# A change to a kernel

A Trainium2 kernel in raw Bass. Each change is traced through the code before it is run; then its result is given, and at the end why.

## The inputs

From the reference program:

~~~python
kernel_name = 'mk_gnn_preln_d4_gnn_r8_5f2e17'
~~~

The reference program's inputs, by name, type and shape:

~~~text
x: float32 [12500, 48]
src: int32 [412500]
dst: int32 [412500]
edge_attr_48: float32 [412500, 48]
edge_type_8: int32 [412500]
edge_weight: float32 [412500]
edge_weight1: float32 [412500, 1]
L1_gnn_eps: float32 [1]
L2_gnn_w: float32 [48, 48]
L2_gnn_b: float32 [48]
L3_gnn_weight1: float32 [8, 48, 48]
L3_gnn_weight2: float32 [8, 48, 48]
L3_gnn_bias1: float32 [48]
L3_gnn_bias2: float32 [48]
~~~

## The kernel

This version passes the check below. Parts that the changes do not touch are left out, as marked.

~~~python
import concourse.bass as bass
from concourse import mybir
from contextlib import ExitStack
F32 = mybir.dt.float32
I32 = mybir.dt.int32
ALU = mybir.AluOpType
ACT = mybir.ActivationFunctionType
AXX = mybir.AxisListType.X
N = 12500
D = 48
E = 412500
RELS = 8
LAYERS = 4
P = 128
J = 9
SB = P * J
NSB = E // SB
SLOTS = 2
ITERS = NSB // SLOTS
TAIL = E - NSB * SB
assert NSB == ITERS * SLOTS and 0 < TAIL <= P
CHUNKS = [(c, min(P, NSB - c)) for c in range(0, NSB, P)]
NC = len(CHUNKS)
W = 64
W_SHIFT = 6
MAX_WINDOWS = (N - 1) // W + 1
ACC_COLS = N + W
NP = 125
NI = N // NP
GI = 20
GROUPS = NI // GI
BANK = 512
PER_BANK = GI // 2
# ... lines 34 to 44 stand in the diff
        def sb(name, shape, dt=F32):
            return ctx.enter_context(nc.sbuf_tensor(name, shape, dt))
        def sem(name):
            return ctx.enter_context(nc.semaphore(name))
        accbuf = sb("accbuf", [P, ACC_COLS])
        x = sb("x", [P, NI * D])
        h = sb("h", [P, NI * D])
        src_tab = sb("src_tab", [P, NSB, J], I32)
        row3_tab = sb("row3_tab", [P, NSB, J], I32)
# ... lines 54 to 57 left out
        onehot = sb("onehot", [P, SLOTS, J, W])
        square = onehot[:].rearrange("p q j w -> p (q j w)")[:, 0:GI * D]
        x_onehot = sb("x_onehot", [P, J, W])
        x_rel = sb("x_rel", [P, J])
        gath = sb("gath", [P, SLOTS, J, D])
        msg = sb("msg", [P, SLOTS, J, D])
# ... lines 64 to 84 stand in the diff
        t_row3 = sb("t_row3", [P, 1], I32)
        t_rel = sb("t_rel", [P, 1])
        t_w = sb("t_w", [P, 1])
        t_w1 = sb("t_w1", [P, 1])
        t_dst_i = sb("t_dst_i", [1, P], I32)
        t_dst = sb("t_dst", [1, P])
        t_minmax = sb("t_minmax", [1, 3])
        t_gath = sb("t_gath", [P, D])
        t_msg = sb("t_msg", [P, D])
# ... lines 94 to 108 stand in the diff
        table_v = table.rearrange("(p i) f -> p (i f)", p=NP)
        table3_v = table3.rearrange("(p i r) f -> p (i r f)", p=NP, r=RELS)
        x_v = x_in.rearrange("(p i) f -> p (i f)", p=NP)
        out_v = out.rearrange("(p i) f -> p (i f)", p=NP)
# ... lines 113 to 122 stand in the diff
        tail_rel_turned = sem("tail_rel_turned")
        span_ready, tail_windows = sem("span_ready"), sem("tail_windows")
        windows_ready = sem("windows_ready")
        dve_chain = sem("dve_chain")
        dve_passed = sem("dve_passed")
# ... lines 128 to 132 left out
        msg_made = [sem(f"msg_made{n}") for n in range(LAYERS)]
        relu_made = sem("relu_made")
        agg_done = [sem(f"agg_done{n}") for n in range(LAYERS)]
        acc_added = [sem(f"acc_added{n}") for n in range(LAYERS)]
        attr_in = [sem(f"attr_in{q}") for q in range(SLOTS)]
        layer_summed = sem("layer_summed")
# ... lines 139 to 145 stand in the diff
        table_written = [sem(f"table_written{n}") for n in range(LAYERS)]
        hT_turned, hT_out = sem("hT_turned"), sem("hT_out")
        h1_done, h1_out = sem("h1_done"), sem("h1_out")
# ... lines 149 to 155 stand in the diff
        ACT_UNITS = 4 * NC * (J // JG)
        def unit_out(eng, u):
            if u < ACT_UNITS:
                eng.wait_ge(turned_out_a, u + 1)
            else:
# ... lines 161 to 166 stand in the diff
        block = ctx.enter_context(nc.Block())
        @block.sync
        def _(sp):
            def load_edges(key, flat):
# ... lines 171 to 179 stand in the diff
            sp.dma_start(t_src[0:TAIL, :], src[t0:E].rearrange("(p a) -> p a", a=1)).then_inc(tail_loaded, 16)
            sp.dma_start(t_type[0:TAIL, :], edge_type[t0:E].rearrange("(p a) -> p a", a=1)).then_inc(tail_loaded, 16)
            sp.dma_start(t_w[0:TAIL, :], edge_weight[t0:E].rearrange("(p a) -> p a", a=1)).then_inc(tail_loaded, 16)
            sp.dma_start(t_w1[0:TAIL, :], edge_weight1[t0:E, :]).then_inc(tail_loaded, 16)
            sp.dma_start(t_dst_i[0:1, 0:TAIL], dst[t0:E].rearrange("(a p) -> a p", a=1)).then_inc(tail_loaded, 16)
            sp.dma_start(t_attr[0:TAIL, :], edge_attr[t0:E, :]).then_inc(tail_loaded, 16)
            load_edges("w1", edge_weight1.rearrange("e a -> (e a)"))
            load_edges("type", edge_type)
            sp.dma_start(eps1[0:NP, :], eps.rearrange("(p a) -> p a", a=1).to_broadcast([NP, 1])).then_inc(small_loaded, 16)
# ... lines 189 to 201 stand in the diff
                    for p0, p1 in SPLITS:
                        c0, c1 = g * GI * D, (g + 1) * GI * D
                        sp.dma_start(table_v[p0:p1, c0:c1], h[p0:p1, c0:c1]).then_inc(table_written[n], 16)
# ... lines 205 to 209 left out
            with sp.Fori(0, ITERS - 1) as i:
                for q in range(SLOTS):
                    sp.wait_ge(msg_made[1], i * SLOTS + (q + 1))
                    s = (i + 1) * SLOTS + q
                    sp.dma_start(attr[:, q], attr_v[bass.ds(s, 1)].rearrange("s p j f -> (s p) j f")).then_inc(attr_in[q], 16)
# ... lines 215 to 221 stand in the diff
            for g in range(GROUPS):
                sp.wait_ge(out_ready, g + 1)
                for p0, p1 in SPLITS:
                    c0, c1 = g * GI * D, (g + 1) * GI * D
                    sp.dma_start(out_v[p0:p1, c0:c1], x[p0:p1, c0:c1]).then_inc(out_stored, 16)
            sp.wait_ge(out_stored, 16 * GROUPS * len(SPLITS))
# ... lines 228 to 247 stand in the diff
                        pool.wait_ge(tail_loaded, 16 * 6)
                    else:
                        pool.wait_ge(msg_made[n - 1], NSB + 1)
                t_rows = t_row3 if n == 3 else t_src
# ... lines 252 to 262 left out
        def _(act):
            tabs = {"src": src_tab, "dst": rel_tab, "w": w_tab, "w1": w1_tab}
            def edge_units(k0, k1):
                for u in range(k0, k1):
                    key, c, j0 = UNITS[u]
                    s0, n = CHUNKS[c]
                    act.wait_ge(turned, u + 1)
# ... lines 270 to 298 stand in the diff
                        load_idx(n, tab, i + 1, q)
                        if n == 1:
                            nc.scalar.activation(msg[:, q], msg[:, q], ACT.Relu).then_inc(relu_made, 1)
                if n == 1:
                    for q in range(SLOTS):
                        act.wait_ge(msg_made[n], (ITERS - 1) * SLOTS + q + 1)
# ... lines 305 to 338 stand in the diff
            chain = [0]
            def link(ins):
                chain[0] += 1
                ins.then_inc(dve_chain, 1)
# ... lines 343 to 369 stand in the diff
                dve.wait_ge(nodes_turned, k + 1)
                xg = group(x, g).rearrange("p (b i) f -> p b i f", b=2)
                pg = group_psum(k).rearrange("p b (i f) -> p b i f", f=D)
                if n < 2:
                    return nc.vector.tensor_tensor(xg, pg, xg, ALU.add)
                bias = (bias_l2 if n == 2 else bias_l3)[0:NP, :].unsqueeze(1).unsqueeze(1).to_broadcast([NP, 2, PER_BANK, D])
                hg = group(h, g).rearrange("p (b i) f -> p b i f", b=2)
# ... lines 377 to 394 stand in the diff
                else:
                    nc.vector.tensor_tensor(to, rows, weight, ALU.mult).then_inc(msg_made[n], 1)
            def further_windows(base, extra, rel, x_rel_v, x_onehot_v):
                with dve.If(extra > 0):
                    with dve.Fori(1, extra + 1) as k:
# ... lines 400 to 409 left out
                        at = nc.s_assert_within(
                            base + kk * W, 0, N - 1,
                            skip_runtime_bounds_check_because="a window starts at or below the highest dst")
                        v = accbuf[0:D, bass.ds(at, W)]
                        nc.vector.tensor_tensor(v, ps[0:D, B_EXTRA, 0:W], v, ALU.add).then_inc(xw_added, 1)
                        dve.wait_ge(xw_added, n_extra).then_inc(dve_passed, 1)
# ... lines 416 to 431 stand in the diff
                        s = i * SLOTS + q
                        dve.wait_ge(gathered[n][q], i * (16 * J) + 16 * J)
                        if n == 1:
# ... lines 435 to 437 left out
                    for q in range(SLOTS):
                        s = i * SLOTS + q
                        base = dve.value_load(win[0:1, bass.ds(s, 1), 0:1].rearrange("p s a -> p (s a)"), min_val=0, max_val=N - 1)
# ... lines 441 to 452 left out
                base = dve.value_load(win[0:1, NSB, 0:1], min_val=0, max_val=N - 1)
                extra = dve.value_load(win[0:1, NSB, 1:2], min_val=0, max_val=MAX_WINDOWS - 1)
                dve.wait_ge(agg_done[n], NSB + 1)
                v = accbuf[0:D, bass.ds(base, W)]
                nc.vector.tensor_tensor(v, ps[0:D, B_AGG, 0:W], v, ALU.add).then_inc(acc_added[n], 1)
# ... lines 458 to 485 stand in the diff
            link(nc.vector.tensor_reduce(t_minmax[:, 1:2], t_dst[:, 0:TAIL], AXX, ALU.max))
            nc.vector.tensor_scalar(t_dst[:, 0:TAIL], t_dst[:, 0:TAIL], t_minmax[:, 0:1], None,
                                    ALU.subtract).then_inc(tail_windows, 1)
            link(nc.vector.tensor_tensor(t_minmax[:, 2:3], t_minmax[:, 1:2], t_minmax[:, 0:1], ALU.subtract))
# ... lines 490 to 537 stand in the diff
        @block.tensor
        def _(pe):
            n_extra = pe.alloc_register("pe_extra")
            pe.reg_mov(n_extra, 0)
            def edge_units(u0, u1):
                for u in range(u0, u1):
                    key, c, j0 = UNITS[u]
                    s0, n = CHUNKS[c]
                    v = {"src": s_src, "dst": s_dst, "w": s_w, "w1": s_w1, "type": s_type}[key]
                    v = v[0:n, c, :].rearrange("s (p j) -> s p j", j=J)
                    if u >= 4:
                        unit_out(pe, u - 4)
                    for j in range(JG):
                        last = nc.tensor.transpose(ps[:, B_GROUP + u % 4, j * P:j * P + n], v[:, :, j0 + j], ident[0:n, 0:n])
                    last.then_inc(turned, 1)
            per = NC * (J // JG)
# ... lines 554 to 559 left out
            edge_units(2 * per, 3 * per)
            for b, col in ((B_AGG, dmin), (B_AGG + 1, dmax)):
                for c, (s0, n) in enumerate(CHUNKS):
                    last = nc.tensor.transpose(ps[0:1, b, s0:s0 + n], col[0:n, c:c + 1], ident[0:n, 0:n])
# ... lines 564 to 576 stand in the diff
                    with pe.Fori(0, extra) as k:
                        pe.reg_add(n_extra, n_extra, 1)
                        pe.wait_ge(xw_onehot, n_extra)
                        for j in range(nj):
                            last = nc.tensor.matmul(ps[0:D, B_EXTRA, 0:W], m[:, j, :], x_onehot_v[:, j, :],
                                                    start=(j == 0), stop=(j == nj - 1))
                        last.then_inc(xw_agg, 1)
            def layer(n):
                ready = relu_made if n == 1 else msg_made[n]
                with pe.Fori(0, ITERS) as i:
                    for q in range(SLOTS):
# ... lines 588 to 590 left out
                        for j in range(J):
                            last = nc.tensor.matmul(ps[0:D, B_AGG + q, 0:W], msg[:, q, j, :], onehot[:, q, j, :],
# ... lines 593 to 596 left out
                pe.wait_ge(onehot_made[n], NSB + 1)
                pe.wait_ge(ready, NSB + 1)
                nc.tensor.matmul(ps[0:D, B_AGG, 0:W], t_msg[0:TAIL, :], t_onehot[0:TAIL, :], start=True,
                                 stop=True).then_inc(agg_done[n], 1)
# ... lines 601 to 610 stand in the diff
                        pe.wait_ge(out_ready, g - 1)
                    elif n < 3 and k >= 2:
                        pe.wait_ge(x_updated, k - 1)
                    to = group_psum(k).rearrange("p b (i f) -> p b i f", f=D)
                    for t in range(GI):
                        v = accbuf[0:D, 0:N].rearrange("f (p i) -> f p i", i=NI)[:, :, g * GI + t]
                        to_t = to[:, t // PER_BANK, t % PER_BANK, :]
                        if n == 2:
                            last = nc.tensor.matmul(to_t, v, w2m[:], start=True, stop=True)
                        else:
                            last = nc.tensor.transpose(to_t, v, ident[0:D, 0:D])
# ... lines 622 to 656 stand in the diff
    import numpy as _np
    import concourse.bacc as _bacc
    from concourse import mybir as _mybir
# ... lines 660 to 670 left out
~~~

## The check

Each version is built for the chip and then run in the instruction-level simulator with its race detector on. The run must end, and the outputs must be finite and agree with the reference within bounds. A version can fail by a data race, a semaphore race, a deadlock, NaN or inf, wrong values, a read of memory that it has not written, or a refusal by the build. The simulator fills memory that was never written with NaN and refuses most reads of bytes that still belong to an earlier tile.

## Change 1, to the kernel above

~~~diff
--- before.py
+++ after.py
@@ -34,11 +34,17 @@
 SPLITS = [(0, 112), (112, NP)]
 LN_EPS = 1e-5
 CI = 4
-CN = CI * NP
+NPAIR = CI // 2
+CN = NPAIR * NP
 NCHUNK = NI // CI
-PAIRS = RELS // 2
 D2 = 2 * D
-B_AGG, B_EXTRA, B_GROUP, B_HT = 0, 2, 3, 7
+HALVES = 2
+RG = RELS // 2
+RH = RELS // HALVES
+LAG_VAR, LAG_H = 2, 3
+STATS = 4
+B_AGG, B_EXTRA, B_GROUP, B_HT = 0, 2, 3, (2, 7)
+IOTA_AT = BANK - W
 def gnn(nc, x_in, src, dst, edge_attr, edge_type, edge_weight, edge_weight1, eps, w_l2, b_l2,
         weight1, weight2, bias1, bias2, out):
     with ExitStack() as ctx:
@@ -64,21 +70,20 @@
         attr = sb("attr", [P, SLOTS, J, D])
         idx = sb("idx", [P, SLOTS, J], I32)
         ident = sb("ident", [P, P])
-        iota_i = sb("iota_i", [P, W], I32)
-        iota = sb("iota", [P, W])
-        start_i = sb("start_i", [P, MAX_WINDOWS], I32)
+        ints = msg[:].rearrange("p q j f -> p (q j f)").bitcast(I32)
+        start_i, iota_i = ints[:, 0:MAX_WINDOWS], ints[:, MAX_WINDOWS:MAX_WINDOWS + W]
+        span = ints[0:1, MAX_WINDOWS + W:MAX_WINDOWS + W + NSB + 1]
         start = sb("start", [P, MAX_WINDOWS])
         dmin = sb("dmin", [P, NC])
         dmax = sb("dmax", [P, NC])
         win = sb("win", [1, NSB + 1, 2], I32)
-        span = sb("span", [1, NSB + 1], I32)
-        stat = sb("stat", [P, 4, 2, GI])
+        stat = sb("stat", [P, 4, STATS, GI])
         eps1 = sb("eps1", [P, 1])
         w2m = sb("w2m", [D, D])
         bias_l2 = sb("bias_l2", [P, D])
         bias_l3 = sb("bias_l3", [P, D])
-        w1s = sb("w1s", [D, RELS, D])
-        w2s = sb("w2s", [D2, PAIRS, D2])
+        w1d = sb("w1d", [D2, RELS, D2])
+        w2d = sb("w2d", [D2, RELS, D2])
         bias_h1 = sb("bias_h1", [D2, 1])
         t_src = sb("t_src", [P, 1], I32)
         t_type = sb("t_type", [P, 1], I32)
@@ -94,15 +99,17 @@
         t_attr = sb("t_attr", [P, D])
         t_onehot = sb("t_onehot", [P, W])
         ps = ctx.enter_context(nc.psum_tensor("ps", [P, 8, BANK], F32))
+        iota = ps[:, B_EXTRA, IOTA_AT:BANK]
+        zero = start[:, 0:1]
         def staged(buf, k):
             return buf[:, k * NC * SB:(k + 1) * NC * SB].rearrange("s (c e) -> s c e", c=NC)
         s_src, s_dst, s_w = (staged(accbuf, k) for k in range(3))
         s_w1, s_type = (scratch[:, k, :].rearrange("s (c e) -> s c e", c=NC) for k in range(2))
         s_src_i, s_dst_i, s_type_i = (a.bitcast(I32) for a in (s_src, s_dst, s_type))
-        hT = accbuf[0:D, 0:2 * CN].rearrange("p (b n) -> p b n", b=2)
+        hT = accbuf[0:D2, 0:2 * CN].rearrange("p (b n) -> p b n", b=2)
         o = 2 * CN
-        h1T = accbuf[0:D2, o:o + 2 * PAIRS * CN].rearrange("p (b r n) -> p b r n", b=2, r=PAIRS)
-        o += 2 * PAIRS * CN
+        h1T = accbuf[0:D2, o:o + 2 * RELS * CN].rearrange("p (b g n) -> p b g n", b=2, g=RG)
+        o += 2 * RELS * CN
         rows3 = accbuf[0:NP, o:o + 2 * CI * RELS * D].rearrange("p (b n) -> p b n", b=2)
         table = nc.dram_tensor("table", [N, D], F32, kind="Internal").ap()
         table3 = nc.dram_tensor("table3", [N * RELS, D], F32, kind="Internal").ap()
@@ -113,10 +120,13 @@
         attr_v = edge_attr[0:NSB * SB, :].rearrange("(s p j) f -> s p j f", p=P, j=J)
         sources = {"src": s_src_i, "dst": s_dst_i, "w": s_w, "type": s_type_i, "w1": s_w1}
         edges_in = {k: sem(f"edges_in_{k}") for k in sources}
-        x_loaded, small_loaded, tail_loaded = sem("x_loaded"), sem("small_loaded"), sem("tail_loaded")
-        w2_zeroed, ident_zeroed, ident_made = sem("w2_zeroed"), sem("ident_zeroed"), sem("ident_made")
+        x_loaded = [sem("x_loaded_first"), sem("x_loaded_rest")]
+        small_loaded, tail_loaded = sem("small_loaded"), sem("tail_loaded")
+        weights_zeroed, ident_zeroed, ident_made = sem("weights_zeroed"), sem("ident_zeroed"), sem("ident_made")
         iota_made, starts_made = sem("iota_made"), sem("starts_made")
         as_float = {k: sem(f"as_float_{k}") for k in ("src", "dst", "type")}
+        consts_made = sem("consts_made")
+        acc_zeroed = sem("acc_zeroed")
         turned = sem("turned")
         turned_out_a, turned_out_v = sem("turned_out_a"), sem("turned_out_v")
         windows_turned, windows_out = sem("windows_turned"), sem("windows_out")
@@ -139,7 +149,7 @@
         xw_shifted, xw_onehot, xw_agg, xw_added = (sem(f"xw_{k}") for k in ("shifted", "onehot", "agg", "added"))
         nodes_turned = sem("nodes_turned")
         x_updated = sem("x_updated")
-        centered, squared = sem("centered"), sem("squared")
+        mean_ready, centered, squared = sem("mean_ready"), sem("centered"), sem("squared")
         square_used = sem("square_used")
         var_ready, dev_ready = sem("var_ready"), sem("dev_ready")
         h_ready = sem("h_ready")
@@ -149,7 +159,7 @@
         rows3_done, rows3_out = sem("rows3_done"), sem("rows3_out")
         rows3_stored = [sem(f"rows3_stored{b}") for b in range(2)]
         out_ready, out_stored = sem("out_ready"), sem("out_stored")
-        SMALL = 6
+        SMALL = 10
         JG = 3
         ORDER = ["src", "dst", "w", "w1", "type"]
         UNITS = [(k, c, j0) for k in ORDER for c in range(NC) for j0 in range(0, J, JG)]
@@ -161,6 +171,11 @@
                 eng.wait_ge(turned_out_v, u - ACT_UNITS + 1)
         def group(buf, g):
             return buf[0:NP, g * GI * D:(g + 1) * GI * D].rearrange("p (i f) -> p i f", f=D)
+        PER_GROUP = GI // CI
+        def rows_before_step(t):
+            return max(0, PER_GROUP * (t - LAG_H) - 2)
+        def relu_before_step(t):
+            return max(0, PER_GROUP * (t - LAG_H) - 1)
         def group_psum(n):
             b = B_GROUP + 2 * (n % 2)
             return ps[0:NP, b:b + 2, 0:PER_BANK * D]
@@ -171,9 +186,11 @@
                 v = flat[0:NSB * SB].rearrange("(s e) -> s e", e=SB)
                 for c, (s0, n) in enumerate(CHUNKS):
                     sp.dma_start(sources[key][0:n, c, :], v[s0:s0 + n, :]).then_inc(edges_in[key], 16)
-            load_edges("src", src)
-            for p0, p1 in SPLITS:
-                sp.dma_start(x[p0:p1, :], x_v[p0:p1, :]).then_inc(x_loaded, 16)
+            for k, (c0, c1) in enumerate(((0, GI * D), (GI * D, NI * D))):
+                for p0, p1 in SPLITS:
+                    sp.dma_start(x[p0:p1, c0:c1], x_v[p0:p1, c0:c1]).then_inc(x_loaded[k], 16)
+                if k == 0:
+                    load_edges("src", src)
             load_edges("dst", dst)
             load_edges("w", edge_weight)
             t0 = NSB * SB
@@ -189,13 +206,13 @@
             sp.dma_start(w2m[:], w_l2).then_inc(small_loaded, 16)
             sp.dma_start(bias_l2[0:NP, :], b_l2.rearrange("(a f) -> a f", a=1).to_broadcast([NP, D])).then_inc(small_loaded, 16)
             sp.dma_start(bias_l3[0:NP, :], bias2.rearrange("(a f) -> a f", a=1).to_broadcast([NP, D])).then_inc(small_loaded, 16)
-            sp.dma_start(w1s[:], weight1.rearrange("r i j -> i r j")).then_inc(small_loaded, 16)
             for k in range(2):
                 sp.dma_start(bias_h1[k * D:(k + 1) * D, :], bias1.rearrange("(p a) -> p a", a=1)).then_inc(small_loaded, 16)
-            sp.wait_ge(w2_zeroed, 1)
-            w2v = weight2.rearrange("(q k) i j -> k i q j", k=2)
-            for k in range(2):
-                sp.dma_start(w2s[k * D:(k + 1) * D, :, k * D:(k + 1) * D], w2v[k]).then_inc(small_loaded, 16)
+            sp.wait_ge(weights_zeroed, 2)
+            for to, of in ((w1d, weight1), (w2d, weight2)):
+                for k in range(2):
+                    sp.dma_start(to[k * D:(k + 1) * D, :, k * D:(k + 1) * D],
+                                 of.rearrange("r i j -> i r j")).then_inc(small_loaded, 16)
             def store_table(n):
                 for g in range(GROUPS):
                     sp.wait_ge(h_ready, n * GROUPS + g + 1)
@@ -215,7 +232,7 @@
             sp.wait_ge(layer_summed, 2)
             store_table(2)
             for c in range(NCHUNK):
-                sp.wait_ge(rows3_out, (c + 1) * CI)
+                sp.wait_ge(rows3_out, (c + 1) * NPAIR * HALVES)
                 w = CI * RELS * D
                 for p0, p1 in SPLITS:
                     sp.dma_start(table3_v[p0:p1, c * w:(c + 1) * w], rows3[p0:p1, c % 2, :]).then_inc(rows3_stored[c % 2], 16)
@@ -228,20 +245,29 @@
         @block.gpsimd
         def _(pool):
             nc.gpsimd.memset(ident[:], 0.0).then_inc(ident_zeroed, 1)
-            nc.gpsimd.memset(w2s[:], 0.0).then_inc(w2_zeroed, 1)
-            nc.gpsimd.iota(iota_i[:], pattern=[[1, W]], base=0, channel_multiplier=0).then_inc(iota_made, 1)
-            nc.gpsimd.iota(start_i[:], pattern=[[W, MAX_WINDOWS]], base=0, channel_multiplier=0).then_inc(starts_made, 1)
+            nc.gpsimd.memset(w1d[:], 0.0).then_inc(weights_zeroed, 1)
+            nc.gpsimd.memset(w2d[:], 0.0).then_inc(weights_zeroed, 1)
+            nc.gpsimd.iota(iota_i, pattern=[[1, W]], base=0, channel_multiplier=0).then_inc(iota_made, 1)
+            nc.gpsimd.iota(start_i, pattern=[[W, MAX_WINDOWS]], base=0, channel_multiplier=0).then_inc(starts_made, 1)
             pool.wait_ge(ident_zeroed, 1)
             nc.gpsimd.affine_select(out=ident[:], in_=ident[:], compare_op=ALU.not_equal, fill=1.0, base=0,
                                     pattern=[[-1, P]], channel_multiplier=1).then_inc(ident_made, 1)
             for n in range(LAYERS):
                 rows = table3 if n == 3 else table
+                for g in range(GROUPS):
+                    k = n * GROUPS + g
+                    pool.wait_ge(mean_ready, k + 1)
+                    nc.gpsimd.tensor_tensor(group(h, g), group(x, g),
+                                            stat[0:NP, 0, k % STATS, :].unsqueeze(2).to_broadcast([NP, GI, D]),
+                                            ALU.add).then_inc(centered, 1)
+                if n in (1, 2):
+                    pool.wait_ge(nodes_turned, n * GROUPS)
+                    nc.gpsimd.memset(accbuf[0:D, :], 0.0).then_inc(acc_zeroed, 1)
                 if n == 3:
                     for b in range(2):
                         pool.wait_ge(rows3_stored[b], 16 * len(SPLITS) * ((NCHUNK + 1 - b) // 2))
                     pool.wait_ge(turned_out_v, len(UNITS) - ACT_UNITS + 1)
-                    if n > 0:
-                        pool.wait_ge(msg_made[n - 1], NSB + 1)
+                    pool.wait_ge(msg_made[n - 1], NSB + 1)
                 else:
                     pool.wait_ge(table_written[n], 16 * GROUPS * len(SPLITS))
                     if n == 0:
@@ -270,29 +296,38 @@
                     nc.scalar.copy(tabs[key][:, s0:s0 + n, j0:j0 + JG].rearrange("p s j -> p j s"),
                                    ps[:, B_GROUP + u % 4, 0:JG * P].rearrange("p (j s) -> p j s", j=JG)[:, :, 0:n]
                                    ).then_inc(turned_out_a, 1)
+            def norm_step(n, t):
+                if t < GROUPS:
+                    k = n * GROUPS + t
+                    act.wait_ge(centered, k + 1)
+                    if k > 0:
+                        act.wait_ge(square_used, k)
+                    nc.scalar.activation(square[0:NP, :], group(h, t).rearrange("p i f -> p (i f)"),
+                                         ACT.Square).then_inc(squared, 1)
+                if 0 <= t - LAG_VAR < GROUPS:
+                    k = n * GROUPS + t - LAG_VAR
+                    act.wait_ge(var_ready, k + 1)
+                    nc.scalar.activation(stat[0:NP, 2, k % STATS, :], stat[0:NP, 1, k % STATS, :],
+                                         ACT.Sqrt).then_inc(dev_ready, 1)
             def norm_part(n):
-                for g in range(GROUPS + 1):
-                    if g < GROUPS:
-                        k = n * GROUPS + g
-                        act.wait_ge(centered, k + 1)
-                        if k > 0:
-                            act.wait_ge(square_used, k)
-                        nc.scalar.activation(square[0:NP, :], group(h, g).rearrange("p i f -> p (i f)"),
-                                             ACT.Square).then_inc(squared, 1)
-                    if g > 0:
-                        k = n * GROUPS + g - 1
-                        act.wait_ge(var_ready, k + 1)
-                        nc.scalar.activation(stat[0:NP, 2, k % 2, :], stat[0:NP, 1, k % 2, :], ACT.Sqrt).then_inc(dev_ready, 1)
+                for t in range(GROUPS + LAG_VAR):
+                    norm_step(n, t)
             def load_idx(n, tab, it, q):
                 s = it * SLOTS + q
                 v = tab[:, bass.ds(s, 1), :].rearrange("p s j -> p (s j)") if not isinstance(s, int) else tab[:, s, :]
                 nc.scalar.copy(idx[:, q, :], v).then_inc(idx_ready[n], 1)
-            def loop_part(n):
+            def first_idx(n):
                 tab = row3_tab if n == 3 else src_tab
                 for q in range(SLOTS):
                     if n > 0:
                         act.wait_ge(gathered[n - 1][q], 16 * J * ITERS)
                     load_idx(n, tab, 0, q)
+            def zero_half():
+                half = ACC_COLS // 2
+                nc.scalar.copy(accbuf[0:D, half:ACC_COLS],
+                               zero[0:D, :].to_broadcast([D, ACC_COLS - half])).then_inc(acc_zeroed, 1)
+            def loop_part(n):
+                tab = row3_tab if n == 3 else src_tab
                 with act.Fori(0, ITERS - 1) as i:
                     for q in range(SLOTS):
                         act.wait_ge(msg_made[n], i * SLOTS + (q + 1))
@@ -305,34 +340,59 @@
                         nc.scalar.activation(msg[:, q], msg[:, q], ACT.Relu).then_inc(relu_made, 1)
                     act.wait_ge(msg_made[n], NSB + 1)
                     nc.scalar.activation(t_msg[0:TAIL, :], t_msg[0:TAIL, :], ACT.Relu).then_inc(relu_made, 1)
+            def float_in_place(key, f, i_):
+                act.wait_ge(edges_in[key], 16 * NC)
+                for c, (_, n) in enumerate(CHUNKS):
+                    nc.scalar.copy(f[0:n, c, :], i_[0:n, c, :]).then_inc(as_float[key], 1)
             per = NC * (J // JG)
+            float_in_place("src", s_src, s_src_i)
+            for t in range(2):
+                norm_step(0, t)
             edge_units(0, per)
-            norm_part(0)
+            for t in range(2, GROUPS + LAG_VAR):
+                norm_step(0, t)
+            act.wait_ge(turned_out_a, per)
+            first_idx(0)
             edge_units(per, 3 * per)
             act.wait_ge(windows_turned, 2)
             nc.scalar.copy(win[:, 0:NSB, 0], ps[0:1, B_AGG, 0:NSB]).then_inc(windows_out, 1)
             nc.scalar.copy(span[:, 0:NSB], ps[0:1, B_AGG + 1, 0:NSB]).then_inc(windows_out, 1)
             act.wait_ge(tail_rel_turned, 1)
             nc.scalar.copy(t_rel[0:TAIL, :], ps[0:TAIL, B_EXTRA, 0:1]).then_inc(windows_out, 1)
-            act.wait_ge(turned_out_a, per)
-            edge_units(3 * per, 4 * per)
+            act.wait_ge(turned, 3 * per)
+            act.wait_ge(consts_made, 2)
+            zero_half()
             loop_part(0)
             norm_part(1)
+            first_idx(1)
+            float_in_place("type", s_type, s_type_i)
+            edge_units(3 * per, 4 * per)
             loop_part(1)
             norm_part(2)
+            first_idx(2)
             loop_part(2)
-            norm_part(3)
-            for c in range(NCHUNK):
-                for r in range(PAIRS):
-                    k = c * PAIRS + r
+            def relu_chunk(c):
+                for g in range(RG):
+                    k = c * RG + g
                     act.wait_ge(h1_done, k + 1)
                     if c >= 2:
-                        act.wait_ge(rows3_done, (c - 1) * CI)
-                    if k == 0:
-                        act.wait_ge(small_loaded, 16 * (SMALL + 3))
-                    nc.scalar.activation(h1T[:, c % 2, r, :], ps[0:D2, B_GROUP + k % 2, 0:CN], ACT.Relu,
+                        act.wait_ge(rows3_done, (c - 1) * NPAIR * HALVES)
+                    nc.scalar.activation(h1T[:, c % 2, g, :], ps[0:D2, B_AGG + k % 2, 0:2 * CN], ACT.Relu,
                                          bias=bias_h1[:]).then_inc(h1_out, 1)
-            act.wait_ge(turned_out_v, len(UNITS) - ACT_UNITS + 1)
+            act.wait_ge(small_loaded, 16 * SMALL)
+            done = 0
+            for t in range(GROUPS + LAG_H):
+                while done < min(NCHUNK, relu_before_step(t)):
+                    relu_chunk(done)
+                    done += 1
+                norm_step(3, t)
+            for c in range(done, NCHUNK):
+                relu_chunk(c)
+            act.wait_ge(turned_out_v, per + 1)
+            first_idx(3)
+            act.wait_ge(rows3_stored[0], 16 * len(SPLITS) * ((NCHUNK + 1) // 2))
+            act.wait_ge(rows3_stored[1], 16 * len(SPLITS) * (NCHUNK // 2))
+            zero_half()
             loop_part(3)
         @block.vector
         def _(dve):
@@ -343,27 +403,26 @@
                 dve.wait_ge(dve_chain, chain[0])
             n_extra = dve.alloc_register("dve_extra")
             dve.reg_mov(n_extra, 0)
-            def norm_a(n, g):
+            def norm_mean(n, g):
                 k = n * GROUPS + g
-                link(nc.vector.tensor_reduce(stat[0:NP, 0, k % 2, :], group(x, g), AXX, ALU.add))
-                link(nc.vector.tensor_scalar(stat[0:NP, 0, k % 2, :], stat[0:NP, 0, k % 2, :], -1.0 / D, None, ALU.mult))
-                nc.vector.tensor_tensor(group(h, g), group(x, g), stat[0:NP, 0, k % 2, :].unsqueeze(2).to_broadcast([NP, GI, D]),
-                                        ALU.add).then_inc(centered, 1)
-            def norm_b(n, g):
+                link(nc.vector.tensor_reduce(stat[0:NP, 0, k % STATS, :], group(x, g), AXX, ALU.add))
+                nc.vector.tensor_scalar(stat[0:NP, 0, k % STATS, :], stat[0:NP, 0, k % STATS, :], -1.0 / D, None,
+                                        ALU.mult).then_inc(mean_ready, 1)
+            def norm_var(n, g):
                 k = n * GROUPS + g
                 dve.wait_ge(squared, k + 1)
-                nc.vector.tensor_reduce(stat[0:NP, 1, k % 2, :], square[0:NP, :].rearrange("p (i f) -> p i f", f=D),
+                nc.vector.tensor_reduce(stat[0:NP, 1, k % STATS, :], square[0:NP, :].rearrange("p (i f) -> p i f", f=D),
                                         AXX, ALU.add).then_inc(square_used, 1)
                 dve.wait_ge(square_used, k + 1)
-                nc.vector.tensor_scalar(stat[0:NP, 1, k % 2, :], stat[0:NP, 1, k % 2, :], 1.0 / D, LN_EPS,
+                nc.vector.tensor_scalar(stat[0:NP, 1, k % STATS, :], stat[0:NP, 1, k % STATS, :], 1.0 / D, LN_EPS,
                                         ALU.mult, ALU.add).then_inc(var_ready, 1)
-            def norm_c(n, g):
+            def norm_h(n, g):
                 k = n * GROUPS + g
                 dve.wait_ge(dev_ready, k + 1)
-                link(nc.vector.reciprocal(stat[0:NP, 3, k % 2, :], stat[0:NP, 2, k % 2, :]))
+                link(nc.vector.reciprocal(stat[0:NP, 3, k % STATS, :], stat[0:NP, 2, k % STATS, :]))
                 nc.vector.scalar_tensor_tensor(
                     out=group(h, g), in0=group(h, g), scalar=0.0,
-                    in1=stat[0:NP, 3, k % 2, :].unsqueeze(2).to_broadcast([NP, GI, D]),
+                    in1=stat[0:NP, 3, k % STATS, :].unsqueeze(2).to_broadcast([NP, GI, D]),
                     op0=ALU.max, op1=ALU.mult).then_inc(h_ready, 1)
             def update_x(n, g):
                 k = n * GROUPS + g
@@ -377,18 +436,23 @@
                 link(nc.vector.tensor_tensor(hg, pg, bias, ALU.add))
                 return nc.vector.scalar_tensor_tensor(out=group(x, g), in0=group(h, g), scalar=0.0, in1=group(x, g),
                                                       op0=ALU.max, op1=ALU.add)
+            def updated(n, g):
+                update_x(n, g).then_inc(x_updated, 1)
+                dve.wait_ge(x_updated, n * GROUPS + g + 1)
+            def norm_step(n, t):
+                if t < GROUPS:
+                    norm_mean(n, t)
+                if 0 <= t - LAG_VAR < GROUPS:
+                    norm_var(n, t - LAG_VAR)
+                if 0 <= t - LAG_H < GROUPS:
+                    norm_h(n, t - LAG_H)
             def norm(n):
-                for g in range(GROUPS + 2):
-                    if g < GROUPS:
-                        if n > 0:
-                            u = update_x(n - 1, g)
-                            u.then_inc(x_updated, 1)
-                            dve.wait_ge(x_updated, (n - 1) * GROUPS + g + 1)
-                        norm_a(n, g)
-                    if 0 < g <= GROUPS:
-                        norm_b(n, g - 1)
-                    if g > 1:
-                        norm_c(n, g - 2)
+                for t in range(GROUPS + LAG_H):
+                    if n > 0 and t < GROUPS:
+                        updated(n - 1, t)
+                    if n == 0 and t < 2:
+                        dve.wait_ge(x_loaded[t], 16 * len(SPLITS))
+                    norm_step(n, t)
             def make_message(n, to, rows, weight, attrs):
                 if n == 1:
                     nc.vector.tensor_tensor(to, rows, attrs, ALU.add).then_inc(msg_made[n], 1)
@@ -416,16 +480,21 @@
             def layer(n):
                 wt = w1_tab if n == 3 else w_tab
                 t_wt = t_w1 if n == 3 else t_w
-                link(nc.vector.memset(accbuf[0:D, :], 0.0))
+                if n in (0, 3):
+                    if n == 0:
+                        dve.wait_ge(turned, 3 * NC * (J // JG))
+                    link(nc.vector.memset(accbuf[0:D, 0:ACC_COLS // 2], 0.0))
                 if n == 1:
                     nc.vector.scalar_tensor_tensor(out=x[0:NP, :], in0=h[0:NP, :], scalar=eps1[0:NP, 0:1],
                                                    in1=x[0:NP, :], op0=ALU.mult, op1=ALU.add).then_inc(dve_chain, 1)
                     chain[0] += 1
+                    row3()
+                dve.wait_ge(acc_zeroed, n + 1)
                 with dve.Fori(0, ITERS) as i:
                     for q in range(SLOTS):
                         s = i * SLOTS + q
                         rel = rel_tab[:, bass.ds(s, 1), :].rearrange("p s j -> p (s j)")
-                        nc.vector.tensor_tensor(onehot[:, q], iota[:].unsqueeze(1).to_broadcast([P, J, W]),
+                        nc.vector.tensor_tensor(onehot[:, q], iota.unsqueeze(1).to_broadcast([P, J, W]),
                                                 rel.unsqueeze(2).to_broadcast([P, J, W]),
                                                 ALU.is_equal).then_inc(onehot_made[n], 1)
                     for q in range(SLOTS):
@@ -458,28 +527,35 @@
                 dve.wait_ge(acc_added[n], NSB + 1)
                 further_windows(base, extra, t_rel[0:TAIL, :], x_rel[0:TAIL, 0:1], x_onehot[0:TAIL, 0:1, :])
                 dve.sem_inc(layer_summed, 1)
-            for key, f, i_ in (("src", s_src, s_src_i),):
-                dve.wait_ge(edges_in[key], 16 * NC)
-                for c, (s0, n) in enumerate(CHUNKS):
-                    nc.vector.tensor_copy(f[0:n, c, :], i_[0:n, c, :]).then_inc(as_float[key], 1)
-            dve.wait_ge(x_loaded, 16 * len(SPLITS))
+            def row3():
+                dve.wait_ge(turned_out_a, NC * (J // JG))
+                for u in range(ACT_UNITS, len(UNITS)):
+                    _, c, j0 = UNITS[u]
+                    s0, n = CHUNKS[c]
+                    dve.wait_ge(turned, u + 1)
+                    nc.vector.scalar_tensor_tensor(
+                        out=row3_tab[:, s0:s0 + n, j0:j0 + JG].rearrange("p s j -> p j s"),
+                        in0=src_tab[:, s0:s0 + n, j0:j0 + JG].rearrange("p s j -> p j s"), scalar=float(RELS),
+                        in1=ps[:, B_GROUP + u % 4, 0:JG * P].rearrange("p (j s) -> p j s", j=JG)[:, :, 0:n],
+                        op0=ALU.mult, op1=ALU.add).then_inc(turned_out_v, 1)
+                nc.vector.scalar_tensor_tensor(out=t_row3[0:TAIL, :], in0=t_src[0:TAIL, :], scalar=float(RELS),
+                                               in1=t_type[0:TAIL, :], op0=ALU.mult, op1=ALU.add).then_inc(turned_out_v, 1)
+            dve.wait_ge(iota_made, 1)
+            nc.vector.tensor_copy(iota, iota_i).then_inc(consts_made, 1)
+            dve.wait_ge(starts_made, 1)
+            nc.vector.tensor_copy(start[:], start_i).then_inc(consts_made, 1)
             norm(0)
-            dve.wait_ge(iota_made, 1)
-            nc.vector.tensor_copy(iota[:], iota_i[:]).then_inc(dve_chain, 1)
-            dve.wait_ge(starts_made, 1)
-            link(nc.vector.tensor_copy(start[:], start_i[:]))
-            chain[0] += 1
-            dve.wait_ge(dve_chain, chain[0])
+            dve.wait_ge(consts_made, 2)
             dve.wait_ge(edges_in["dst"], 16 * NC)
             for c, (s0, n) in enumerate(CHUNKS):
-                d = s_dst[0:n, c, :]
-                link(nc.vector.tensor_copy(d, s_dst_i[0:n, c, :]))
+                d = s_dst_i[0:n, c, :]
                 nc.vector.tensor_reduce(dmin[0:n, c:c + 1], d, AXX, ALU.min).then_inc(dve_chain, 1)
                 chain[0] += 1
                 link(nc.vector.tensor_reduce(dmax[0:n, c:c + 1], d, AXX, ALU.max))
                 nc.vector.tensor_tensor(dmax[0:n, c:c + 1], dmax[0:n, c:c + 1], dmin[0:n, c:c + 1],
                                         ALU.subtract).then_inc(as_float["dst"], 1)
-                nc.vector.tensor_scalar(d, d, dmin[0:n, c:c + 1], None, ALU.subtract).then_inc(as_float["dst"], 1)
+                nc.vector.tensor_scalar(s_dst[0:n, c, :], d, dmin[0:n, c:c + 1], None,
+                                        ALU.subtract).then_inc(as_float["dst"], 1)
             dve.wait_ge(tail_loaded, 16 * 6)
             link(nc.vector.tensor_copy(t_dst[:, 0:TAIL], t_dst_i[:, 0:TAIL]))
             link(nc.vector.tensor_reduce(t_minmax[:, 0:1], t_dst[:, 0:TAIL], AXX, ALU.min))
@@ -490,48 +566,50 @@
             link(nc.vector.tensor_copy(win[:, NSB, 0:1], t_minmax[:, 0:1]))
             link(nc.vector.tensor_copy(span[:, NSB:NSB + 1], t_minmax[:, 2:3]))
             dve.wait_ge(windows_out, 3)
-            nc.vector.tensor_scalar(win[:, :, 1], span[:], W_SHIFT, None, ALU.logical_shift_right).then_inc(windows_ready, 1)
+            nc.vector.tensor_scalar(win[:, :, 1], span, W_SHIFT, None, ALU.logical_shift_right).then_inc(windows_ready, 1)
             dve.wait_ge(windows_ready, 1)
-            dve.wait_ge(edges_in["type"], 16 * NC)
-            for c, (s0, n) in enumerate(CHUNKS):
-                nc.vector.tensor_copy(s_type[0:n, c, :], s_type_i[0:n, c, :]).then_inc(as_float["type"], 1)
-            dve.wait_ge(turned_out_a, NC * (J // JG))
-            for u in range(ACT_UNITS, len(UNITS)):
-                _, c, j0 = UNITS[u]
-                s0, n = CHUNKS[c]
-                dve.wait_ge(turned, u + 1)
-                nc.vector.scalar_tensor_tensor(
-                    out=row3_tab[:, s0:s0 + n, j0:j0 + JG].rearrange("p s j -> p j s"),
-                    in0=src_tab[:, s0:s0 + n, j0:j0 + JG].rearrange("p s j -> p j s"), scalar=float(RELS),
-                    in1=ps[:, B_GROUP + u % 4, 0:JG * P].rearrange("p (j s) -> p j s", j=JG)[:, :, 0:n],
-                    op0=ALU.mult, op1=ALU.add).then_inc(turned_out_v, 1)
-            nc.vector.scalar_tensor_tensor(out=t_row3[0:TAIL, :], in0=t_src[0:TAIL, :], scalar=float(RELS),
-                                           in1=t_type[0:TAIL, :], op0=ALU.mult, op1=ALU.add).then_inc(turned_out_v, 1)
             dve.wait_ge(turned_out_a, 3 * NC * (J // JG))
-            dve.wait_ge(small_loaded, 16 * (SMALL + 3))
+            dve.wait_ge(small_loaded, 16 * SMALL)
             link(nc.vector.tensor_scalar_add(eps1[0:NP, :], eps1[0:NP, :], 1.0))
+            def turn_out_h(c):
+                dve.wait_ge(hT_turned, c + 1)
+                if c >= 2:
+                    dve.wait_ge(h1_done, (c - 1) * RG)
+                nc.vector.tensor_copy(
+                    hT[:, c % 2, :].rearrange("p (t n) -> p t n", t=NPAIR),
+                    ps[0:D2, B_HT[c % 2], 0:NPAIR * P].rearrange("p (t n) -> p t n", t=NPAIR)[:, :, 0:NP]).then_inc(hT_out, 1)
+            def rows_chunk(c):
+                if c == 0:
+                    turn_out_h(0)
+                    turn_out_h(1)
+                if c + 2 < NCHUNK:
+                    turn_out_h(c + 2)
+                if c >= 2:
+                    dve.wait_ge(rows3_stored[c % 2], 16 * len(SPLITS) * (c // 2))
+                for t in range(NPAIR):
+                    for half in range(HALVES):
+                        k = (c * NPAIR + t) * HALVES + half
+                        dve.wait_ge(rows3_done, k + 1)
+                        to = rows3[:, c % 2, 2 * t * RELS * D:2 * (t + 1) * RELS * D].rearrange(
+                            "p (a r f) -> p a r f", a=2, r=RELS)[:, :, half * RH:(half + 1) * RH, :]
+                        of = ps[0:NP, B_GROUP + k % 4, 0:RH * D2].rearrange("p (r a f) -> p a r f", r=RH, a=2)
+                        nc.vector.tensor_copy(to, of).then_inc(rows3_out, 1)
             for n in range(LAYERS):
                 if n == 3:
-                    for c in range(NCHUNK + 1):
-                        if c < NCHUNK:
-                            dve.wait_ge(hT_turned, c + 1)
-                            nc.vector.tensor_copy(
-                                hT[:, c % 2, :].rearrange("p (i n) -> p i n", i=CI),
-                                ps[0:D, B_HT, 0:CI * P].rearrange("p (i n) -> p i n", i=CI)[:, :, 0:NP]).then_inc(hT_out, 1)
-                        if c > 0:
-                            cc = c - 1
-                            if cc >= 2:
-                                dve.wait_ge(rows3_stored[cc % 2], 16 * len(SPLITS) * (cc // 2))
-                            for t in range(CI):
-                                k = cc * CI + t
-                                dve.wait_ge(rows3_done, k + 1)
-                                w = RELS * D
-                                nc.vector.tensor_copy(rows3[:, cc % 2, t * w:(t + 1) * w],
-                                                      ps[0:NP, B_GROUP + 2 + k % 2, 0:w]).then_inc(rows3_out, 1)
+                    for g in range(GROUPS):
+                        updated(2, g)
+                    done = 0
+                    for t in range(GROUPS + LAG_H):
+                        while done < min(NCHUNK, rows_before_step(t)):
+                            rows_chunk(done)
+                            done += 1
+                        norm_step(3, t)
+                    for c in range(done, NCHUNK):
+                        rows_chunk(c)
                     for b in range(2):
                         dve.wait_ge(rows3_stored[b], 16 * len(SPLITS) * ((NCHUNK + 1 - b) // 2))
                 layer(n)
-                if n < 3:
+                if n < 2:
                     norm(n + 1)
             for g in range(GROUPS):
                 update_x(3, g).then_inc(out_ready, 1)
@@ -564,13 +642,8 @@
                 last.then_inc(windows_turned, 1)
             pe.wait_ge(tail_windows, 1)
             nc.tensor.transpose(ps[0:TAIL, B_EXTRA, 0:1], t_dst[0:1, 0:TAIL], ident[0:1, 0:1]).then_inc(tail_rel_turned, 1)
-            pe.wait_ge(edges_in["w1"], 16 * NC)
-            edge_units(3 * per, 4 * per)
-            pe.wait_ge(as_float["type"], NC)
-            edge_units(4 * per, 5 * per)
             pe.wait_ge(windows_ready, 1)
-            unit_out(pe, ACT_UNITS - 1)
-            unit_out(pe, len(UNITS) - 1)
+            unit_out(pe, 3 * per - 1)
             def further_windows(extra, m, x_onehot_v):
                 nj = x_onehot_v.shape[1]
                 with pe.If(extra > 0):
@@ -601,10 +674,18 @@
                 extra = pe.value_load(win[0:1, NSB, 1:2], min_val=0, max_val=MAX_WINDOWS - 1)
                 further_windows(extra, t_msg[0:TAIL, :].unsqueeze(1), x_onehot[0:TAIL, 0:1, :])
             for n in range(LAYERS):
+                if n == 1:
+                    pe.wait_ge(x_updated, GROUPS)
+                    pe.wait_ge(edges_in["w1"], 16 * NC)
+                    edge_units(3 * per, 4 * per)
+                    pe.wait_ge(as_float["type"], NC)
+                    edge_units(4 * per, 5 * per)
+                    unit_out(pe, ACT_UNITS - 1)
+                    unit_out(pe, len(UNITS) - 1)
                 layer(n)
                 pe.wait_ge(layer_summed, n + 1)
                 if n == 2:
-                    pe.wait_ge(small_loaded, 16 * (SMALL + 3))
+                    pe.wait_ge(small_loaded, 16 * SMALL)
                 for g in range(GROUPS):
                     k = n * GROUPS + g
                     if n == 3 and g >= 2:
@@ -622,35 +703,47 @@
                     last.then_inc(nodes_turned, 1)
                 if n == 2:
                     def turn_h(c):
-                        pe.wait_ge(h_ready, 3 * GROUPS + (c * CI) // GI + 1)
-                        if c >= 1:
-                            pe.wait_ge(hT_out, c)
-                        for t in range(CI):
-                            last = nc.tensor.transpose(ps[0:D, B_HT, t * P:t * P + NP],
-                                                       h[0:NP, (c * CI + t) * D:(c * CI + t + 1) * D], ident[0:NP, 0:NP])
+                        pe.wait_ge(h_ready, 3 * GROUPS + c // PER_GROUP + 1)
+                        if c >= 2:
+                            pe.wait_ge(hT_out, c - 1)
+                        for t in range(NPAIR):
+                            at = (c * CI + 2 * t) * D
+                            last = nc.tensor.transpose(ps[0:D2, B_HT[c % 2], t * P:t * P + NP], h[0:NP, at:at + D2],
+                                                       ident[0:NP, 0:NP])
                         last.then_inc(hT_turned, 1)
-                    pe.wait_ge(x_updated, 3 * GROUPS)
-                    turn_h(0)
-                    for c in range(NCHUNK):
+                    def products(c):
                         pe.wait_ge(hT_out, c + 1)
-                        for r in range(PAIRS):
-                            k = c * PAIRS + r
+                        for g in range(RG):
+                            k = c * RG + g
                             if k >= 2:
                                 pe.wait_ge(h1_out, k - 1)
-                            nc.tensor.matmul(ps[0:D2, B_GROUP + k % 2, 0:CN], w1s[:, 2 * r:2 * r + 2, :].rearrange("i r j -> i (r j)"),
-                                             hT[:, c % 2, :], start=True, stop=True).then_inc(h1_done, 1)
+                            for r in range(2):
+                                last = nc.tensor.matmul(ps[0:D2, B_AGG + k % 2, r * CN:(r + 1) * CN], w1d[:, 2 * g + r, :],
+                                                        hT[:, c % 2, :], start=True, stop=True)
+                            last.then_inc(h1_done, 1)
+                    turn_h(0)
+                    turn_h(1)
+                    products(0)
+                    for c in range(NCHUNK):
                         if c + 1 < NCHUNK:
-                            turn_h(c + 1)
-                        pe.wait_ge(h1_out, (c + 1) * PAIRS)
-                        for t in range(CI):
-                            k = c * CI + t
-                            if k >= 2:
-                                pe.wait_ge(rows3_out, k - 1)
-                            for r in range(PAIRS):
-                                last = nc.tensor.matmul(ps[0:NP, B_GROUP + 2 + k % 2, r * D2:(r + 1) * D2],
-                                                        h1T[:, c % 2, r, t * NP:(t + 1) * NP], w2s[:, r, :],
-                                                        start=True, stop=True)
-                            last.then_inc(rows3_done, 1)
+                            products(c + 1)
+                        if c + 2 < NCHUNK:
+                            turn_h(c + 2)
+                        pe.wait_ge(h1_out, (c + 1) * RG)
+                        if c == 0:
+                            pe.wait_ge(x_updated, 3 * GROUPS)
+                        for t in range(NPAIR):
+                            for half in range(HALVES):
+                                k = (c * NPAIR + t) * HALVES + half
+                                if k >= 4:
+                                    pe.wait_ge(rows3_out, k - 3)
+                                for r in range(RH):
+                                    rel = half * RH + r
+                                    at = (rel % 2) * CN + t * NP
+                                    last = nc.tensor.matmul(ps[0:NP, B_GROUP + k % 4, r * D2:(r + 1) * D2],
+                                                            h1T[:, c % 2, rel // 2, at:at + NP], w2d[:, rel, :],
+                                                            start=True, stop=True)
+                                last.then_inc(rows3_done, 1)
 _INS = ['x', 'src', 'dst', 'edge_attr_48', 'edge_type_8', 'edge_weight', 'edge_weight1', 'L1_gnn_eps', 'L2_gnn_w',
         'L2_gnn_b', 'L3_gnn_weight1', 'L3_gnn_weight2', 'L3_gnn_bias1', 'L3_gnn_bias2']
 def kernel(**inputs):
~~~

### Trace

1. Diff in order.
- Constants: NPAIR=2, CN=250, RG=4, RH=4, HALVES=2, LAG_VAR=2, LAG_H=3, STATS=4, B_HT=(2,7), IOTA_AT=448.
- SBUF: `start_i`, `iota_i`, `span` become views of `msg`; `stat` grows; block weights `w1d`, `w2d` replace `w1s`, `w2s`.
- `iota` moves to PSUM bank 2, `zero` is `start[:,0:1]`; `hT`, `h1T` reshaped in `accbuf`.
- Semaphores: `x_loaded` pair, `weights_zeroed`, `consts_made`, `acc_zeroed`, `mean_ready`; SMALL=10.
- SP: x load split, block weight loads, `rows3_out` target rewritten.
- Pool: centering, `accbuf` memset for n=1,2.
- ACT: stepped norm, float casts, `zero_half`, `relu_chunk` interleaved with norm 3.
- DVE: mean/var/h split, `row3` in layer 1, `rows_chunk` interleaved with norm 3.
- PE: w1/type units moved to n=1, `products`, `turn_h` reordered.

2. Space. N=12500, NSB=358, NC=3, tables 12888 B each. Sum: accbuf 50256, x and h 38400, five tables 64440, scratch (definition not printed; its views need at least 2*3456*4=27648), onehot 4608, x_onehot 2304, x_rel 36, gath/msg/attr 10368, idx 72, ident 512, start 784, dmin/dmax 24, win 2872, stat 1280, eps1 4, w2m and biases 576, w1d/w2d 6144, bias_h1 4, six t columns 24, t_dst pair 1024, t_minmax 12, t_gath/msg/attr 576, t_onehot 256. Total 212224 against about 208 KiB, the usable figure the Trainium skill gives on its SBUF page. It leaves about 600 B, enough for small padding if scratch is no larger.

3. Do the `msg` views outlive their data? 196+64+359 = 619 words of 864. `iota_i` and `start_i` are copied before `norm(0)`; `span` is last read before `windows_ready`, which precedes DVE's first message in layer 0. Written and read under one alias, so this holds.

4. `iota` in bank 2, columns 448 to 511. PE writes columns 0:64 there (extra windows), 0:1 (tail) and 0:253 (`turn_h`). A start flag clears bits, not data, by the skill's PSUM page. Could DVE read `iota` while PE writes bank 2? In the extra windows PE waits `xw_onehot` and DVE adds only after the product (the middle lines are not printed); at the tail transpose DVE's printed work touches SBUF only; during the chunk phase DVE does not read `iota`.

5. `small_loaded`: eps, w2m, two biases make 4, bias_h1 2, block weights 4, total 10. `weights_zeroed` 2 precedes the four block loads.

6. `accbuf` zeroing. Layer 0: DVE and ACT both wait `turned` 27, so all three staged arrays have been transposed. `acc_zeroed` reaches 1 (ACT), 2 and 3 (Pool, after `nodes_turned` 5 and 10), 4 (ACT, after both `rows3_stored`). DVE waits n+1. Each increment after the first follows the previous layer's node transposes or, for layer 2, its node products, so no value can be met early.

7. Units w1/type in n=1: PE waits `x_updated` 5, freeing banks 3 to 6. ACT takes w1 after `norm_part(1)`, having cast type; DVE's `row3` takes type units with `turned` 37 to 45. PE needs unit u-4 out; ACT and DVE both arrive at those with no wait on each other that points back.

8. PSUM widths in the layer-3 product: 2*CN=500 columns in banks 0/1, RH*D2=384 in banks 3 to 6; `w1d[:, 2 * g + r, :]` is 96x96 against `hT` on 96 partitions. All fit a bank.

9. Norm steps for n=0, pipeline alone. ACT step t: Square(t) waits `square_used` ≥ k, meaning var of every earlier group, up to group t-1; then Sqrt(t-2). DVE step t: mean(t), var(t-2), h(t-3). ACT Square(2) needs var(1), run by DVE at step 3 before h(0). h(0) needs Sqrt(0), which ACT runs after Square(2). ACT Square(3) needs var(2), run by DVE at step 4. So for t=2 to 4 ACT's step t finishes only inside DVE's step t+1. Without other work this advances, through steps 0 to 7.

10. The same steps for n=3 with chunks in between. `relu_before_step(t)` is max(0, 5*(t-3)-1): 0 at t=0..3, 4 at t=4. `rows_before_step(t)` is max(0, 5*(t-3)-2): 0 at t≤3, 3 at t=4. In both loops the chunks run before `norm_step(3, t)`.

11. Does ACT get to its first `relu_chunk` before DVE needs it? Counts enter layer 3 at 15.
- DVE t=2: mean(2), var(0): `square_used` 16.
- DVE t=3: mean(3), var(1): `square_used` 17, then h(0) waits `dev_ready` 16.
- ACT t=2: Square(2) waits 17, met; Sqrt(0) gives `dev_ready` 16. DVE then posts `h_ready` 16.
- ACT t=3: no chunk; k=18, `centered` 19 arrives from Pool, then `act.wait_ge(square_used, k)` wants 18. Value is 17. The 18th increment is var(2), at DVE step t=4.
- DVE t=4: `while done < min(NCHUNK, rows_before_step(t))` runs `rows_chunk(0)` first. `turn_out_h(0)` and `(1)` pass. `turn_out_h(2)` waits `hT_turned` 3.
- PE: turn_h(0), turn_h(1), `products(0)`: k=0 and 1 go, k=2 executes `pe.wait_ge(h1_out, k - 1)`, needing 1. `turn_h(2)` stands after `products(1)`.
- `h1_out` is incremented only in `relu_chunk`, whose first call on ACT is at t=4, after step t=3 has passed.

12. Is there a way out? `square_used` is incremented once per group, only by the `tensor_reduce` in `norm_var`; the next line is a wait. ACT's queue is in order, so the relu cannot overtake the Square behind the blocked wait. PE cannot pass its h1_out wait. Pool has centered group 3 and waits for mean(4), also in DVE's step 4. SP waits `rows3_out`. Cycle: ACT on var(2), DVE on `hT_turned` 3, PE on `h1_out` 1, ACT. It has no dependence on timing or data.

13. Remaining: row stores wait `(c + 1) * 4`, matching four copies per chunk; `rows3_done` (c-1)*4 guards `h1T` reuse. Neither alters the cycle.

14. Weighing. The cycle in layer 3 is certain on every schedule. The nearest rivals are the tight space sum, which comes out below the limit, and the bank 2 sharing, which the waits order. Layers 0 to 2 should run through, and the kernel is then expected to stop with ACT, DVE and PE waiting on each other.

Verdict before the run: it deadlocks (chance of passing: 4 in 100).

### Result

The version failed with a data race.

~~~text
RaceCondition: Single-core race (core 0)
READ(h) without proper synchronization with prior op WRITE(h) which is DVE instruction #1166, but this READ is only synchronized with DVE instructions through #1165.
Prior Instruction I-1674 : DVE TensorScalarPtr wait:S[dve_chain]>=34 out=[dt.float32@h_set+3840:[[4800, 125], [1, 960]]] in=[dt.float32@h_set+3840:[[4800, 125], [1, 960]], 0, dt.float32@stat_set+260:[[320, 125], [1, 20], [0, 48]]] op0=AluOpType.max reverse0=False op1=AluOpType.mult reverse1=False apply_transpose=False is_tensor_scalar_addr=False is_scalar_tensor_tensor=True is_tensor_tensor_scan=False negate_second_output=False  update:S[h_ready]++1
Current Instruction I-1675 : DVE TensorScalarPtr out=[dt.float32@x_set:[[4800, 125], [1, 4800]]] in=[dt.float32@h_set:[[4800, 125], [1, 4800]], dt.float32@eps1_set:[[1, 125], [1, 1]], dt.float32@x_set:[[4800, 125], [1, 4800]]] op0=AluOpType.mult reverse0=False op1=AluOpType.add reverse1=False apply_transpose=False is_tensor_scalar_addr=False is_scalar_tensor_tensor=True is_tensor_tensor_scan=False negate_second_output=False  update:S[dve_chain]++1
~~~

## Trying a fix

The message: read I-1675 of `h` in layer 1 follows DVE's write I-1674 (group 4, offset 3840 = 4*960), which increments `h_ready`; DVE is synchronized only through #1165. The wait `dve_chain` >= 34 is I-1674's own. `norm(1)` ends with this `norm_h` write, and the next read multiplies `h` by `eps1`. Formerly `link(nc.vector.memset(accbuf[0:D, :], 0.0))` stood between, and its wait covered the write. `if n in (0, 3):` removed it for layer 1. A wait on `h_ready` for 2*5 supplies the order without restoring the memset. Layer 2 has no such read of `h`. Separately, steps 11 and 12 hold: `rows_before_step(4)` of 3 puts `rows_chunk` before var(2), which ACT needs before its first relu. Rows must start one step later.

~~~diff
--- before.py
+++ after.py
@@ -174,5 +174,5 @@
         PER_GROUP = GI // CI
         def rows_before_step(t):
-            return max(0, PER_GROUP * (t - LAG_H) - 2)
+            return max(0, PER_GROUP * (t - LAG_H - 1) - 2)
         def relu_before_step(t):
             return max(0, PER_GROUP * (t - LAG_H) - 1)
@@ -486,4 +486,5 @@
                     link(nc.vector.memset(accbuf[0:D, 0:ACC_COLS // 2], 0.0))
                 if n == 1:
+                    dve.wait_ge(h_ready, (n + 1) * GROUPS)
                     nc.vector.scalar_tensor_tensor(out=x[0:NP, :], in0=h[0:NP, :], scalar=eps1[0:NP, 0:1],
                                                    in1=x[0:NP, :], op0=ALU.mult, op1=ALU.add).then_inc(dve_chain, 1)
~~~

`h_ready` reaches 10 only once group 4 of layer 1 is written, so the read is ordered. The row counts become 0, 3, 8, 13 at t=4 to 7, while relu has 4, 9, 14 at t=4 to 6; var(2) then precedes the rows, and each row step has the extra relu chunk that `turn_out_h` needs. Space is unchanged. Races in layers 1 to 3, not yet reached, remain the main risk, but a pass is likelier than not. Chance of passing: 77 in 100.

The patched version passed the check.

The run confirms the two edits together; neither was tested alone, and the patched version was not run on a chip. The `h_ready` wait cures the race and adds no needless order, since the `x` update reads all five groups. The later rows give up part of their overlap with the layer-3 norm. "Rows must start one step later" is too strong: on DVE, `norm_step(3, t)` before the chunks would also break the cycle.

## Why change 1 failed

The Trainium skill's VectorE page says the DRAIN does not make a same-engine read-after-write safe, so a wait or an explicit drain must order the pair. Before the change, the memset's chained wait did so by accident; `dve.wait_ge(acc_zeroed, n + 1)` comes after the read. The skill's stale cases read fresh data at once; here 3840 fp32 elements pass first, about 4 µs at one element a cycle and 0.96 GHz. Harm on a chip is therefore unclear.

The trace in hindsight. Step 6 went wrong by omission. It followed `acc_zeroed` but did not list the wait that left with `link(nc.vector.memset(accbuf[0:D, :], 0.0))`. No step looked at the new neighbours in layer 1, `norm_h(1, 4)` and the `x` update. Step 14's "Layers 0 to 2 should run through" was thus unchecked, and it is false, so the verdict named the wrong failure. The printed `.then_inc(h_ready, 1)`, followed by an `in0=h[0:NP, :]` read with no wait or explicit drain on DVE between them, shows the gap.

The cycle of steps 10 to 12 stands up to a recount, but the race in layer 1 comes first, so it was never run. The patched version does not have it: at t=4 DVE has no rows to do and runs var(2), so ACT passes Square(3) and reaches `relu_chunk` before DVE's first `rows_chunk` at t=5 needs it.

To carry over. When a wait leaves an engine's stream, alone or with its instruction, check the instructions that stood before it against those after it for a needed order that only that wait had given, as here a write and then a read of the same bytes. Do this for every layer before ranking a fault in a later layer first.
